# A change to a kernel

A Trainium2 kernel in Tile for eight cores. Each change is traced through the code before it is run; then its result is given, and at the end why.

## The inputs

From the reference program:

~~~python
kernel_name = 'mk_adj_resnorm_d1_adj_r2_423bc6'
~~~

The reference program's inputs, by name, type and shape, before any split over the cores:

~~~text
x: bfloat16 [16, 512, 384]
adj: bfloat16 [16, 512, 512]
L0_gnn_wq: bfloat16 [384, 384]
L0_gnn_bq: bfloat16 [384]
L0_gnn_wk: bfloat16 [384, 384]
L0_gnn_bk: bfloat16 [384]
L0_gnn_wv: bfloat16 [384, 384]
L0_gnn_bv: bfloat16 [384]
L0_gnn_wo: bfloat16 [384, 384]
L0_gnn_bo: bfloat16 [384]
L0_gnn_w1: bfloat16 [384, 1536]
L0_gnn_b1: bfloat16 [1536]
L0_gnn_w2: bfloat16 [1536, 384]
L0_gnn_b2: bfloat16 [384]
L0_gnn_alpha1: bfloat16 [384]
L0_gnn_gamma1: bfloat16 [384]
L0_gnn_alpha2: bfloat16 [384]
L0_gnn_gamma2: bfloat16 [384]
~~~

## The kernel

This version passes the check below.

~~~python
from contextlib import ExitStack
from concourse import bass, mybir
from concourse.libnrt import PhysicalAddress, get_dma_mask_from_physical, logical_to_physical_core_id
from concourse.masks import make_identity
AF = mybir.ActivationFunctionType
ALU = mybir.AluOpType
BF = mybir.dt.bfloat16
F32 = mybir.dt.float32
ET = mybir.EngineType
NB = 2
N = 512
D = 384
H = 8
DH = 48
F = 1536
KC = D // 128
FB = F // 128
TB = N // 128
EPS = 1e-6
LN_EPS = 1e-5
SCALE = DH ** -0.5
P = "L0_gnn_"
def input_shard_spec():
    c = ("core_a", "core_b", "hbm")
    return {"x": (c, None, None), "adj": (c, None, None)}
def _phys(logical, node):
    return logical_to_physical_core_id(logical, node, trn_type="TRN2")
class Kernel:
    def __init__(self, tc, ins, out):
        self.tc, self.nc, self.ins, self.out = tc, tc.nc, ins, out
    def mm(self, name):
        return self.ps.tile([128, 512], F32, name=name, tag="mm", bufs=3)
    def mmb(self, name):
        return self.ps.tile([128, 512], BF, name=name, tag="mm", bufs=3)
    def load_inputs(self):
        nc, ins, c = self.nc, self.ins, self.const
        self.x = [c.tile([128, TB, D], BF, name=f"x{b}") for b in range(NB)]
        self.adj = [self.att.tile([128, TB, N], BF, name=f"adj{b}") for b in range(NB)]
        self.ident = c.tile([128, 128], BF, name="ident")
        warm = c.tile([128, N], BF, name="warm")
        nc.vector.memset(warm[:], 0.0)
        make_identity(nc, self.ident[:])
        q = nc.sync
        def lx(b):
            q.dma_start(out=self.x[b][:], in_=ins["x"][b].rearrange("(j p) d -> p j d", p=128))
        def la(b):
            q.dma_start(out=self.adj[b][:], in_=ins["adj"][b].rearrange("(j p) k -> p j k", p=128))
        def lw(name, kc, n, pool=None, **kw):
            t = (c if pool is None else pool).tile([128, kc, n], BF, name=name, **kw)
            q.dma_start(out=t[:], in_=ins[P + name].rearrange("(c p) n -> p c n", p=128))
            return t
        for j in range(0, TB, 2):
            q.dma_start(out=self.x[0][:, j:j + 2], in_=ins["x"][0].rearrange("(j p) d -> p j d", p=128)[:, j:j + 2])
        wq0 = lw("wq", KC, D, self.att)
        wk0 = lw("wk", KC, D, self.att)
        rows = c.tile([32, 128], BF, name="rows")
        nc.vector.memset(rows[:], 0.0)
        a = nc.scalar
        for i, nm in enumerate(("bq", "bk")):
            a.dma_start(
                out=rows[4 * i:4 * i + 4, :].rearrange("r (s e) -> r s e", s=2)[:, :, 0:DH],
                in_=ins[P + nm].rearrange("(r s e) -> r s e", s=2, e=DH),
            )
        a.dma_start(out=rows[8:20, :], in_=ins[P + "b1"].rearrange("(r e) -> r e", e=128))
        for i, nm in enumerate(("alpha1", "gamma1", "bv")):
            a.dma_start(out=rows[20 + 3 * i:23 + 3 * i, :], in_=ins[P + nm].rearrange("(r e) -> r e", e=128))
        la(0)
        self.wv = lw("wv", KC, D)
        self.wo = lw("wo", KC, D)
        bc = {}
        for nm in ("bo", "gamma2", "b2", "alpha2"):
            bc[nm] = c.tile([128, D], BF, name=nm + "_bc")
        self.bc = bc
        def lbc(*nms):
            for nm in nms:
                q.dma_start(out=bc[nm][:], in_=ins[P + nm][:].partition_broadcast(128))
        lx(1)
        la(1)
        lbc("bo", "gamma2", "b2", "alpha2")
        self.w1 = lw("w1", KC, F)
        self.w2 = lw("w2", FB, D)
        wp = self.mm("warm_ps")
        for _ in range(9):
            nc.tensor.matmul(wp[:], lhsT=warm[:, 0:128], rhs=warm[:], start=True, stop=True)
        self.wq = c.tile([128, KC, H, 64], BF, name="wqp")
        self.wk = c.tile([128, KC, H, 64], BF, name="wkp")
        nc.vector.memset(self.wq[:, :, :, DH:64], 0.0)
        nc.vector.memset(self.wk[:, :, :, DH:64], 0.0)
        for src, dst in ((wq0, self.wq), (wk0, self.wk)):
            nc.vector.tensor_copy(dst[:, :, :, 0:DH], src[:].rearrange("p c (h e) -> p c h e", e=DH))
        self.rows = rows
        self.cols = c.tile([128, 32], F32, name="cols")
        self.bvc = c.tile([128, KC], BF, name="bvc")
        self.nhalf = c.tile([128, TB], F32, name="nhalf")
        nc.vector.memset(self.nhalf[:], -0.5)
        self.ones = c.tile([128, 1], BF, name="ones")
        nc.vector.memset(self.ones[:], 1.0)
        self.chk = [c.tile([128, 9, TB], F32, name=f"chk{b}") for b in range(NB)]
        self.amin = [c.tile([128, 1], F32, name=f"amin{b}") for b in range(NB)]
        self.xT = [c.tile([128, KC, N], BF, name=f"xT{b}") for b in range(NB)]
        self.x1T = [c.tile([128, KC, N], BF, name=f"x1T{b}") for b in range(NB)]
        self.hT = [c.tile([128, FB, N], BF, name=f"hT{b}") for b in range(NB)]
        self.ctxT = [c.tile([128, KC, N], BF, name=f"ctxT{b}") for b in range(NB)]
        self.r = [c.tile([128, TB, D], BF, name=f"r{b}") for b in range(NB)]
        self.ctx = [c.tile([128, TB, D], BF, name=f"ctx{b}") for b in range(NB)]
        at = self.att
        self.qT = [at.tile([128, H // 2, N], BF, name=f"qT{b}") for b in range(NB)]
        self.kT = [at.tile([128, H // 2, N], BF, name=f"kT{b}") for b in range(NB)]
        self.expA = [at.tile([128, TB, N], BF, name=f"expA{b}") for b in range(NB)]
        self.va = [at.tile([128, TB, H, DH + 1], BF, name=f"va{b}") for b in range(NB)]
        for b in range(NB):
            nc.gpsimd.memset(self.va[b][:, :, :, DH:DH + 1], 1.0)
        self.Ps = {}
    def columns(self):
        nc = self.nc
        pr = self.mmb("rows_ps")
        nc.tensor.transpose(pr[:, 0:32], self.rows[:], self.ident[0:32, 0:32])
        nc.vector.tensor_copy(self.cols[:], pr[:, 0:32])
        nc.vector.tensor_copy(self.bvc[:], pr[:, 26:29])
    def consts_cb(self):
        nc, c = self.nc, self.const
        cp = self.mm("cb_ps")
        for k in range(KC):
            nc.tensor.matmul(cp[:, 0:D], lhsT=self.bvc[:, k:k + 1].to_broadcast([128, 128]), rhs=self.wo[:, k, :], start=k == 0, stop=k == KC - 1)
        self.cb = c.tile([128, D], BF, name="cb")
        nc.vector.tensor_add(self.cb[:], cp[:, 0:D], self.bc["bo"][:])
    def consts_xg(self, b):
        for t in range(TB):
            self.nc.gpsimd.tensor_add(self.x[b][:, t], self.x[b][:, t], self.bc["gamma2"][:])
    def xt(self, b, c):
        nc = self.nc
        p = self.mmb("xT_ps")
        for j in range(TB):
            nc.tensor.transpose(p[:, j * 128:(j + 1) * 128], self.x[b][:, j, c * 128:(c + 1) * 128], self.ident[:])
        i = nc.vector.tensor_copy(self.xT[b][:, c, :], p[:])
        if b == 0 and c == KC - 1:
            self.first = i
    def qk(self, b, hp, which=(0, 1)):
        nc = self.nc
        for i in which:
            w, dst, col = ((self.wq, self.qT[b], 0), (self.wk, self.kT[b], 4))[i]
            p = self.mm("qk_ps")
            for c in range(KC):
                nc.tensor.matmul(p[:], lhsT=w[:, c, 2 * hp:2 * hp + 2, :].rearrange("p h e -> p (h e)"), rhs=self.xT[b][:, c, :], start=c == 0, stop=c == KC - 1)
            bias = self.cols[:, col + hp:col + hp + 1]
            if col:
                nc.scalar.activation(dst[:, hp, :], p[:], AF.Identity, bias=bias)
            else:
                nc.vector.tensor_scalar(out=dst[:, hp, :], in0=p[:], scalar1=bias, scalar2=SCALE, op0=ALU.add, op1=ALU.mult)
    def adjt(self, b, kb):
        nc = self.nc
        p = self.mmb("adjT_ps")
        for j in range(TB):
            nc.tensor.transpose(p[:, j * 128:(j + 1) * 128], self.adj[b][:, j, kb * 128:(kb + 1) * 128], self.ident[:])
        nc.scalar.activation(self.expA[b][:, kb, :], p[:], AF.Exp, accum_out=self.chk[b][:, 8, kb:kb + 1])
    def v(self, b, t):
        nc = self.nc
        p = self.mm("v_ps")
        for c in range(KC):
            nc.tensor.matmul(p[:, 0:D], lhsT=self.xT[b][:, c, t * 128:(t + 1) * 128], rhs=self.wv[:, c, :], start=c == 0, stop=c == KC - 1)
        nc.vector.tensor_copy(self.va[b][:, t, :, 0:DH], p[:, 0:D].rearrange("p (h e) -> p h e", e=DH))
    def score(self, b, hp, kb):
        nc = self.nc
        s = self.ps.tile([128, 2, 512], F32, name="s", tag="s", bufs=2)
        for hh in range(2):
            r = slice(64 * hh, 64 * hh + DH)
            nc.tensor.matmul(s[:, hh, :], lhsT=self.kT[b][r, hp, kb * 128:(kb + 1) * 128], rhs=self.qT[b][r, hp, :], start=True, stop=True)
        e = self.att.tile([128, 2, N], BF, name="e", bufs=6)
        nc.scalar.activation(e[:], s[:], AF.Exp)
        pt = self.att.tile([128, 2, N], BF, name="pt", bufs=10)
        eng = nc.gpsimd if kb == 0 and (b, hp) != (0, 0) else nc.vector
        eng.tensor_mul(pt[:], e[:], self.expA[b][:, kb:kb + 1, :].to_broadcast([128, 2, N]))
        self.Ps[b, hp, kb] = pt
    def scores(self, b, hp):
        for kb in range(TB):
            self.score(b, hp, kb)
    def pv(self, b, hp, hh):
        nc = self.nc
        if hh == 0:
            self.pvt = self.ps.tile([128, 2, TB, DH + 1], F32, name="pv", tag="pv", bufs=1)
        pv = self.pvt
        if True:
            for t in range(TB):
                for i, kb in enumerate((1, 2, 0, 3)):
                    nc.tensor.matmul(pv[:, hh, t, :], lhsT=self.Ps[b, hp, kb][:, hh, t * 128:(t + 1) * 128], rhs=self.va[b][:, kb, 2 * hp + hh, :], start=i == 0, stop=i == TB - 1)
        if hh == 0:
            return
        rz = self.chk[b][:, 2 * hp:2 * hp + 2, :]
        nc.vector.reciprocal(rz, pv[:, :, :, DH])
        self.last_ctx = nc.vector.tensor_mul(
            self.ctx[b][:, :, 2 * hp * DH:(2 * hp + 2) * DH].rearrange("p t (s e) -> p t s e", s=2),
            pv[:, :, :, 0:DH].rearrange("p s t e -> p t s e"),
            rz.rearrange("p s t -> p t s").unsqueeze(3).to_broadcast([128, TB, 2, DH]),
        )
        if hp == H // 2 - 1:
            self.range_check(b)
    def adj_min(self, b):
        with self.tc.issue_after(self.last_ctx.ins):
            self._adj_min(b)
    def _adj_min(self, b):
        nc = self.nc
        src = self.adj[b][:].rearrange("p j k -> p (j k)")
        m = self.att.tile([128, 1024], BF, name="adjm", bufs=1)
        n = 1024
        while n >= 64:
            i = nc.vector.tensor_tensor(out=m[:, 0:n], in0=src[:, 0:n], in1=src[:, n:2 * n], op=ALU.min)
            src = m[:]
            n //= 2
        nc.vector.tensor_reduce(out=self.amin[b][:], in_=m[:, 0:64], axis=mybir.AxisListType.X, op=ALU.min)
    def range_check(self, b):
        nc, sm = self.nc, self.sm
        hi = sm.tile([128, 1], F32, name="rzhi", bufs=2)
        lo = sm.tile([128, 1], F32, name="rzlo", bufs=2)
        t = [sm.tile([128, 1], F32, name=f"rt{i}", bufs=2) for i in range(2)]
        self.okm = sm.tile([128, 1], BF, name="okm", bufs=2)
        rz = self.chk[b][:].rearrange("p h t -> p (h t)")
        nc.vector.tensor_reduce(out=hi[:], in_=rz, axis=mybir.AxisListType.X, op=ALU.max)
        nc.vector.tensor_reduce(out=lo[:], in_=rz, axis=mybir.AxisListType.X, op=ALU.min)
        nc.vector.tensor_scalar(out=t[0][:], in0=hi[:], scalar1=1e13, scalar2=None, op0=ALU.is_le)
        nc.vector.scalar_tensor_tensor(out=t[1][:], in0=lo[:], scalar=1e-30, in1=t[0][:], op0=ALU.is_ge, op1=ALU.mult)
        nc.vector.scalar_tensor_tensor(out=self.okm[:], in0=self.amin[b][:], scalar=-32.0, in1=t[1][:], op0=ALU.is_ge, op1=ALU.mult)
    def safe_flag(self, b):
        nc = self.nc
        cnt = self.const.tile([1, 1], mybir.dt.int32, name=f"cnt{b}")
        p = self.mm("ok_ps")
        nc.tensor.matmul(p[0:1, 0:1], lhsT=self.okm[:], rhs=self.ones[:], start=True, stop=True)
        nc.vector.tensor_copy(cnt[:], p[0:1, 0:1])
        return cnt
    def exact_attn(self, b):
        nc = self.nc
        qT = self.qT[b][:].rearrange("p g n -> p (g n)")
        kT = self.kT[b][:].rearrange("p g n -> p (g n)")
        va = self.va[b][:].rearrange("p t h e -> p t (h e)")
        with self.tc.For_i(0, H // 2, 1) as i:
            qh = self.att.tile([128, N], BF, name="xq", bufs=1)
            kh = self.att.tile([128, N], BF, name="xk", bufs=1)
            vh = self.att.tile([128, TB, 2 * (DH + 1)], BF, name="xv", bufs=1)
            nc.vector.tensor_copy(qh[:], qT[:, bass.ds(i * N, N)])
            nc.vector.tensor_copy(kh[:], kT[:, bass.ds(i * N, N)])
            nc.vector.tensor_copy(vh[:], va[:, :, bass.ds(i * (2 * (DH + 1)), 2 * (DH + 1))])
            for hh in range(2):
                r = slice(64 * hh, 64 * hh + DH)
                for t in range(TB):
                    s = self.mm("xs_ps")
                    nc.tensor.matmul(s[:], lhsT=qh[r, t * 128:(t + 1) * 128], rhs=kh[r, :], start=True, stop=True)
                    sc = self.att.tile([128, N], F32, name="xsc", bufs=1)
                    nc.vector.tensor_add(sc[:], s[:], self.adj[b][:, t, :])
                    nm = self.sm.tile([128, 1], F32, name="xnm", bufs=2)
                    nc.vector.tensor_reduce(out=nm[:], in_=sc[:], axis=mybir.AxisListType.X, op=ALU.max, negate=True)
                    e = self.att.tile([128, N], BF, name="xe", bufs=1)
                    nc.scalar.activation(e[:], sc[:], AF.Exp, bias=nm[:, 0:1])
                    pp = self.mmb("xp_ps")
                    for kb in range(TB):
                        nc.tensor.transpose(pp[:, kb * 128:(kb + 1) * 128], e[:, kb * 128:(kb + 1) * 128], self.ident[:])
                    pT = self.att.tile([128, N], BF, name="xpT", bufs=1)
                    nc.vector.tensor_copy(pT[:], pp[:])
                    o = self.mm("xo_ps")
                    for kb in range(TB):
                        nc.tensor.matmul(o[:, 0:DH + 1], lhsT=pT[:, kb * 128:(kb + 1) * 128], rhs=vh[:, kb, hh * (DH + 1):(hh + 1) * (DH + 1)], start=kb == 0, stop=kb == TB - 1)
                    rz = self.sm.tile([128, 1], F32, name="xrz", bufs=2)
                    nc.vector.reciprocal(rz[:], o[:, DH:DH + 1])
                    nc.vector.tensor_scalar_mul(self.ctx[b][:, t, bass.ds(i * (2 * DH) + hh * DH, DH)], o[:, 0:DH], rz[:, 0:1])
    def fallback(self, b, cnt, redo=None):
        flag = self.nc.values_load(cnt[:], min_val=0, max_val=128)
        with self.tc.If(flag < 128, preferred_fallthrough_block=False):
            self.exact_attn(b)
            if redo:
                redo()
    def rstd(self, ss, n, scale, eps, name):
        nc = self.nc
        v = self.sm.tile([128, TB], F32, name=name + "v", bufs=2)
        o = self.sm.tile([128, TB], F32, name=name + "o", bufs=2)
        nc.vector.tensor_scalar(out=v[:, 0:n], in0=ss, scalar1=scale, scalar2=eps, op0=ALU.mult, op1=ALU.add)
        nc.gpsimd.tensor_tensor(out=o[:, 0:n], in0=v[:, 0:n], in1=self.nhalf[:, 0:n], op=ALU.pow)
        return o
    def ctxt(self, b, c):
        nc = self.nc
        p = self.mmb("ctxT_ps")
        for t in range(TB):
            nc.tensor.transpose(p[:, t * 128:(t + 1) * 128], self.ctx[b][:, t, c * 128:(c + 1) * 128], self.ident[:])
        nc.vector.tensor_copy(self.ctxT[b][:, c, :], p[:])
    def wo_mm(self, b, t):
        nc, r, ctxT = self.nc, self.r[b], self.ctxT[b]
        if t % 2 == 0:
            self.ss = self.sm.tile([128, 2], F32, name="ss", bufs=2)
        junk = self.act.tile([128, D], BF, name="junk", tag="junk", bufs=1)
        p = self.mm("wo_ps")
        tok = slice(t * 128, (t + 1) * 128)
        for c in range(KC):
            nc.tensor.matmul(p[:, 0:D], lhsT=ctxT[:, c, tok], rhs=self.wo[:, c, :], start=c == 0, stop=False, skip_group_check=True)
        for c in range(KC):
            nc.tensor.matmul(p[:, c * 128:(c + 1) * 128], lhsT=self.xT[b][:, c, tok], rhs=self.ident[:], start=False, stop=c == KC - 1, skip_group_check=True)
        nc.vector.tensor_add(r[:, t], p[:, 0:D], self.cb[:])
        nc.scalar.activation(junk[:], r[:, t], AF.Square, accum_out=self.ss[:, t % 2:t % 2 + 1])
        if t % 2:
            rs = self.rstd(self.ss[:], 2, 1.0 / D, EPS, "rs1")
            for i in range(2):
                nc.vector.tensor_scalar_mul(r[:, t - 1 + i], r[:, t - 1 + i], rs[:, i:i + 1])
    def x1t(self, b):
        nc = self.nc
        for c in range(KC):
            p = self.mmb("x1T_ps")
            for t in range(TB):
                nc.tensor.transpose(p[:, t * 128:(t + 1) * 128], self.r[b][:, t, c * 128:(c + 1) * 128], self.ident[:])
            nc.vector.tensor_scalar(out=self.x1T[b][:, c, :], in0=p[:], scalar1=self.cols[:, 20 + c:21 + c], scalar2=self.cols[:, 23 + c:24 + c], op0=ALU.mult, op1=ALU.add)
    def ffn1(self, b, f):
        nc = self.nc
        p = self.mm("f1_ps")
        for c in range(KC):
            nc.tensor.matmul(p[:], lhsT=self.w1[:, c, f * 128:(f + 1) * 128], rhs=self.x1T[b][:, c, :], start=c == 0, stop=c == KC - 1)
        nc.scalar.activation(self.hT[b][:, f, :], p[:], AF.Silu, bias=self.cols[:, 8 + f:9 + f])
    def ffn2(self, b, t, y):
        nc = self.nc
        hT = self.hT[b]
        junk = self.act.tile([128, D], BF, name="junk2", tag="junk", bufs=1)
        p = self.mm("f2_ps")
        tok = slice(t * 128, (t + 1) * 128)
        for f in range(FB):
            nc.tensor.matmul(p[:, 0:D], lhsT=hT[:, f, tok], rhs=self.w2[:, f, :], start=f == 0, stop=False, skip_group_check=True)
        for c in range(KC):
            nc.tensor.matmul(p[:, c * 128:(c + 1) * 128], lhsT=self.x1T[b][:, c, tok], rhs=self.ident[:], start=False, stop=c == KC - 1, skip_group_check=True)
        r2 = self.act.tile([128, D], BF, name="r2", bufs=2)
        nc.vector.tensor_add(r2[:], p[:, 0:D], self.bc["b2"][:])
        ss = self.sm.tile([128, 1], F32, name="ss2", bufs=2)
        nc.scalar.activation(junk[:], r2[:], AF.Square, accum_out=ss[:])
        rs = self.rstd(ss[:], 1, 1.0 / D, EPS, "rs2")
        y0 = self.act.tile([128, D], BF, name="y0", bufs=2)
        nc.vector.scalar_tensor_tensor(out=y0[:], in0=r2[:], scalar=rs[:, 0:1], in1=self.bc["alpha2"][:], op0=ALU.mult, op1=ALU.mult)
        nc.vector.tensor_add(y0[:], y0[:], self.x[b][:, t])
        st = self.sm.tile([128, 6], F32, name="st", bufs=2)
        mv = self.sm.tile([128, 2], F32, name="mv", bufs=2)
        nc.vector.bn_stats(out=st[:], in_=y0[:])
        nc.vector.bn_aggr(out=mv[:], in_=st[:])
        rs3 = self.rstd(mv[:, 1:2], 1, 1.0, LN_EPS, "rs3")
        nc.vector.tensor_scalar(out=y, in0=y0[:], scalar1=mv[:, 0:1], scalar2=rs3[:, 0:1], op0=ALU.subtract, op1=ALU.mult)
def kernel(tc, ins, outs):
    nc = tc.nc
    out = outs[0]
    pieces = [(0, 0, 2), (0, 2, 4)] + [(1, t, t + 1) for t in range(TB)]
    with (
        tc.sbuf_pool(name="const", bufs=1) as const,
        tc.sbuf_pool(name="act", bufs=1) as act,
        tc.sbuf_pool(name="sm", bufs=1) as sm,
        tc.psum_pool(name="ps", bufs=1) as ps,
        ExitStack() as stack,
    ):
        k = Kernel(tc, ins, out)
        k.const, k.act, k.sm, k.ps = const, act, sm, ps
        pid = nc.sync.partition_id()
        y = [const.tile([128, e - s, D], BF, name=f"y{i}") for i, (b, s, e) in enumerate(pieces)]
        attpool = tc.sbuf_pool(name="att", bufs=1)
        k.att = attpool.__enter__()
        k.load_inputs()
        scratch = sm.tile([128, 1], F32, name="scratch")
        def redo():
            for c in range(KC):
                k.ctxt(1, c)
            nc.scalar.activation(scratch[:], k.cols[:, 0:1], AF.Silu)
        def q(b, hp):
            return lambda: k.qk(b, hp, [0])
        def kk(b, hp):
            return lambda: k.qk(b, hp, [1])
        def adjt(b, kb):
            return lambda: k.adjt(b, kb)
        def v(b, t):
            return lambda: k.v(b, t)
        def pv(b, hp, hh):
            return lambda: k.pv(b, hp, hh)
        def xt(b, c):
            return lambda: k.xt(b, c)
        def amin(b):
            return lambda: k.adj_min(b)
        def wo(b, t):
            return lambda: k.wo_mm(b, t)
        def ctxt(b, c):
            return lambda: k.ctxt(b, c)
        def f1(b, f):
            return lambda: k.ffn1(b, f)
        def flag(b):
            def go():
                k.cnt = k.safe_flag(b)
            return go
        def fall(b, r=None):
            return lambda: k.fallback(b, k.cnt, r)
        def x1t(b):
            return lambda: k.x1t(b)
        windows = [
            [[adjt(0, 1), q(0, 1)], [adjt(0, 2), kk(0, 1)], [adjt(0, 3), v(0, 0)], [v(0, 1)]],
            [[q(0, 2)], [kk(0, 2), v(0, 2)], [v(0, 3), pv(0, 0, 0)], [pv(0, 0, 1), xt(1, 0)]],
            [[q(0, 3), amin(0)], [kk(0, 3), xt(1, 1)], [pv(0, 1, 0), xt(1, 2)], [pv(0, 1, 1), adjt(1, 0)]],
            [[q(1, 0), adjt(1, 1)], [kk(1, 0), adjt(1, 2)], [pv(0, 2, 0), v(1, 0)], [pv(0, 2, 1), adjt(1, 3)]],
            [[q(1, 1), amin(1)], [kk(1, 1), v(1, 1)], [v(1, 2), pv(0, 3, 0)], [pv(0, 3, 1), v(1, 3)]],
            [[q(1, 2)], [kk(1, 2), k.consts_cb], [flag(0), pv(1, 0, 0)], [pv(1, 0, 1), fall(0), ctxt(0, 0), ctxt(0, 1)]],
            [[q(1, 3), ctxt(0, 2)], [kk(1, 3)], [wo(0, 0), pv(1, 1, 0)], [pv(1, 1, 1), wo(0, 1)]],
            [[wo(0, 2)], [wo(0, 3)], [ctxt(1, 0), pv(1, 2, 0)], [pv(1, 2, 1), ctxt(1, 1)]],
        ]
        tail = [
            x1t(0), f1(0, 0), pv(1, 3, 0), pv(1, 3, 1), f1(0, 1), f1(0, 2), flag(1), ctxt(1, 2), f1(0, 3), f1(0, 4), fall(1, redo),
            wo(1, 0), wo(1, 1), f1(0, 5), wo(1, 2), wo(1, 3), f1(0, 6), f1(0, 7), f1(0, 8), f1(0, 9), x1t(1), f1(0, 10), f1(0, 11),
        ]
        for c in range(KC):
            k.xt(0, c)
        k.columns()
        with tc.manual_schedule(engines={ET.PE}):
            k.qk(0, 0)
            k.adjt(0, 0)
            for i, w in enumerate(windows):
                for kb in range(TB):
                    k.score(i // 4, i % 4, kb)
                    for step in w[kb]:
                        step()
            for step in tail:
                step()
        k.consts_xg(0)
        k.consts_xg(1)
        attpool.__exit__(None, None, None)
        rxpool = stack.enter_context(tc.sbuf_pool(name="rxp", bufs=1))
        rx = [rxpool.tile([128, 7, e - s, D], BF, name=f"rx{i}") for i, (b, s, e) in enumerate(pieces)]
        with tc.collective(replica_groups=[list(range(8))], shared_outs=[t[:] for t in rx], sems=len(pieces)) as cc:
            def send(i, first=False):
                for arm in tc.SwitchCoreId([ET.Pool], n=256):
                    r = arm.logical % 8
                    base = arm.logical - r
                    if r == 0:
                        if first:
                            cc.wait_entry_barrier(synchronizes=[t[:] for t in rx])
                        continue
                    dp = _phys(base, arm.node_id_4)
                    pa = PhysicalAddress.from_phys(dp)
                    mask = get_dma_mask_from_physical(arm.pa.phys, dp)
                    cc.remote_dma(rx[i][:, r - 1], y[i][:], remote_sem=cc.sems[i], pid=pa.pnc, routing_id=pa.rid, dma_engine_mask=mask)
            for i in range(2):
                k.ffn2(0, 2 * i, y[i][:, 0])
                k.ffn2(0, 2 * i + 1, y[i][:, 1])
                send(i, first=i == 0)
            for f in range(FB):
                k.ffn1(1, f)
            for t in range(TB):
                k.ffn2(1, t, y[2 + t][:, 0])
                send(2 + t)
            for arm in tc.SwitchCoreId([ET.Pool], n=256):
                if arm.logical % 8:
                    continue
                inc = sum(
                    get_dma_mask_from_physical(_phys(arm.logical + s, arm.node_id_4), arm.pa.phys).bit_count()
                    for s in range(1, 8)
                )
                for i in range(len(pieces)):
                    cc.wait_inc(cc.sems[i], inc, acquire=[rx[i][:]])
        o4 = out.rearrange("(r b) (j p) d -> b p r j d", b=NB, p=128)
        for kk in tc.Switch({ET.SP: pid}, n=8):
            if kk:
                continue
            for i, (b, s, e) in enumerate(pieces):
                for j in range(s, e):
                    nc.sync.dma_start(out=o4[b, :, 0, j], in_=y[i][:, j - s])
                    nc.sync.dma_start(out=o4[b, :, 1:8, j], in_=rx[i][:, :, j - s])
~~~

## The check

Each version is built for the chip and then run in the instruction-level simulator with its race detector on. The run must end, and the outputs must be finite and agree with the reference within bounds. A version can fail by a data race, a semaphore race, a deadlock, NaN or inf, wrong values, a read of memory that it has not written, or a refusal by the build. The simulator fills memory that was never written with NaN and refuses most reads of bytes that still belong to an earlier tile. Tile gives a tile its slot at its first write; tiles of one tag take their slots in the order in which the code first writes them, while other ready work may be reordered; a deadlock over slots is found when the kernel is built.

## Change 1, to the kernel above

~~~diff
--- before.py
+++ after.py
@@ -35,7 +35,8 @@
     def load_inputs(self):
         nc, ins, c = self.nc, self.ins, self.const
         self.x = [c.tile([128, TB, D], BF, name=f"x{b}") for b in range(NB)]
-        self.adj = [self.att.tile([128, TB, N], BF, name=f"adj{b}") for b in range(NB)]
+        self.adjT = [self.att.tile([128, TB, N], BF, name=f"adjT{b}") for b in range(NB)]
+        self.xT = [c.tile([128, KC, N], BF, name=f"xT{b}") for b in range(NB)]
         self.ident = c.tile([128, 128], BF, name="ident")
         warm = c.tile([128, N], BF, name="warm")
         nc.vector.memset(warm[:], 0.0)
@@ -44,7 +45,7 @@
         def lx(b):
             q.dma_start(out=self.x[b][:], in_=ins["x"][b].rearrange("(j p) d -> p j d", p=128))
         def la(b):
-            q.dma_start(out=self.adj[b][:], in_=ins["adj"][b].rearrange("(j p) k -> p j k", p=128))
+            q.dma_start_transpose(out=self.adjT[b][:], in_=ins["adj"][b])
         def lw(name, kc, n, pool=None, **kw):
             t = (c if pool is None else pool).tile([128, kc, n], BF, name=name, **kw)
             q.dma_start(out=t[:], in_=ins[P + name].rearrange("(c p) n -> p c n", p=128))
@@ -68,15 +69,17 @@
         self.wv = lw("wv", KC, D)
         self.wo = lw("wo", KC, D)
         bc = {}
-        for nm in ("bo", "gamma2", "b2", "alpha2"):
+        for nm in ("bo", "gamma2", "b2", "alpha2", "alpha1", "gamma1"):
             bc[nm] = c.tile([128, D], BF, name=nm + "_bc")
         self.bc = bc
         def lbc(*nms):
             for nm in nms:
                 q.dma_start(out=bc[nm][:], in_=ins[P + nm][:].partition_broadcast(128))
+        lbc("bo")
+        q.dma_start_transpose(out=self.xT[1][:], in_=ins["x"][1])
+        la(1)
         lx(1)
-        la(1)
-        lbc("bo", "gamma2", "b2", "alpha2")
+        lbc("gamma2", "alpha1", "gamma1", "b2", "alpha2")
         self.w1 = lw("w1", KC, F)
         self.w2 = lw("w2", FB, D)
         wp = self.mm("warm_ps")
@@ -95,12 +98,14 @@
         nc.vector.memset(self.nhalf[:], -0.5)
         self.ones = c.tile([128, 1], BF, name="ones")
         nc.vector.memset(self.ones[:], 1.0)
-        self.chk = [c.tile([128, 9, TB], F32, name=f"chk{b}") for b in range(NB)]
+        self.chk = [c.tile([128, 34], F32, name=f"chk{b}") for b in range(NB)]
         self.amin = [c.tile([128, 1], F32, name=f"amin{b}") for b in range(NB)]
-        self.xT = [c.tile([128, KC, N], BF, name=f"xT{b}") for b in range(NB)]
         self.x1T = [c.tile([128, KC, N], BF, name=f"x1T{b}") for b in range(NB)]
         self.hT = [c.tile([128, FB, N], BF, name=f"hT{b}") for b in range(NB)]
         self.ctxT = [c.tile([128, KC, N], BF, name=f"ctxT{b}") for b in range(NB)]
+        self.g1b2 = c.tile([128, D], BF, name="g1b2")
+        self.xr = [c.tile([128, TB, D], BF, name=f"xr{b}") for b in range(NB)]
+        self.u = self.xr
         self.r = [c.tile([128, TB, D], BF, name=f"r{b}") for b in range(NB)]
         self.ctx = [c.tile([128, TB, D], BF, name=f"ctx{b}") for b in range(NB)]
         at = self.att
@@ -110,7 +115,7 @@
         self.va = [at.tile([128, TB, H, DH + 1], BF, name=f"va{b}") for b in range(NB)]
         for b in range(NB):
             nc.gpsimd.memset(self.va[b][:, :, :, DH:DH + 1], 1.0)
-        self.Ps = {}
+        self.Ps, self.es = {}, {}
     def columns(self):
         nc = self.nc
         pr = self.mmb("rows_ps")
@@ -124,6 +129,15 @@
             nc.tensor.matmul(cp[:, 0:D], lhsT=self.bvc[:, k:k + 1].to_broadcast([128, 128]), rhs=self.wo[:, k, :], start=k == 0, stop=k == KC - 1)
         self.cb = c.tile([128, D], BF, name="cb")
         nc.vector.tensor_add(self.cb[:], cp[:, 0:D], self.bc["bo"][:])
+    def consts_xr(self, b):
+        for t in range(TB):
+            self.nc.gpsimd.tensor_add(self.xr[b][:, t], self.x[b][:, t], self.cb[:])
+    def consts_g1b2(self):
+        self.nc.gpsimd.tensor_add(self.g1b2[:], self.bc["gamma1"][:], self.bc["b2"][:])
+    def resid(self, b, t):
+        nc = self.nc
+        nc.vector.tensor_mul(self.u[b][:, t], self.r[b][:, t], self.bc["alpha1"][:])
+        nc.vector.tensor_add(self.u[b][:, t], self.u[b][:, t], self.g1b2[:])
     def consts_xg(self, b):
         for t in range(TB):
             self.nc.gpsimd.tensor_add(self.x[b][:, t], self.x[b][:, t], self.bc["gamma2"][:])
@@ -143,16 +157,13 @@
             for c in range(KC):
                 nc.tensor.matmul(p[:], lhsT=w[:, c, 2 * hp:2 * hp + 2, :].rearrange("p h e -> p (h e)"), rhs=self.xT[b][:, c, :], start=c == 0, stop=c == KC - 1)
             bias = self.cols[:, col + hp:col + hp + 1]
-            if col:
+            if col and (b, hp) not in ((1, 0), (1, 1)):
                 nc.scalar.activation(dst[:, hp, :], p[:], AF.Identity, bias=bias)
             else:
-                nc.vector.tensor_scalar(out=dst[:, hp, :], in0=p[:], scalar1=bias, scalar2=SCALE, op0=ALU.add, op1=ALU.mult)
-    def adjt(self, b, kb):
-        nc = self.nc
-        p = self.mmb("adjT_ps")
-        for j in range(TB):
-            nc.tensor.transpose(p[:, j * 128:(j + 1) * 128], self.adj[b][:, j, kb * 128:(kb + 1) * 128], self.ident[:])
-        nc.scalar.activation(self.expA[b][:, kb, :], p[:], AF.Exp, accum_out=self.chk[b][:, 8, kb:kb + 1])
+                nc.vector.tensor_scalar(out=dst[:, hp, :], in0=p[:], scalar1=bias, scalar2=1.0 if col else SCALE, op0=ALU.add, op1=ALU.mult)
+    def expa(self, b, half):
+        r = slice(2 * half, 2 * half + 2)
+        self.nc.scalar.activation(self.expA[b][:, r, :], self.adjT[b][:, r, :], AF.Exp, accum_out=self.chk[b][:, 32 + half:33 + half])
     def v(self, b, t):
         nc = self.nc
         p = self.mm("v_ps")
@@ -167,13 +178,13 @@
             nc.tensor.matmul(s[:, hh, :], lhsT=self.kT[b][r, hp, kb * 128:(kb + 1) * 128], rhs=self.qT[b][r, hp, :], start=True, stop=True)
         e = self.att.tile([128, 2, N], BF, name="e", bufs=6)
         nc.scalar.activation(e[:], s[:], AF.Exp)
+        self.es[b, hp, kb] = e
+    def mult(self, b, hp, kb):
+        nc = self.nc
         pt = self.att.tile([128, 2, N], BF, name="pt", bufs=10)
-        eng = nc.gpsimd if kb == 0 and (b, hp) != (0, 0) else nc.vector
-        eng.tensor_mul(pt[:], e[:], self.expA[b][:, kb:kb + 1, :].to_broadcast([128, 2, N]))
+        eng = nc.gpsimd if kb == 0 and (b, hp) not in ((0, 0), (1, 3)) else nc.vector
+        eng.tensor_mul(pt[:], self.es[b, hp, kb][:], self.expA[b][:, kb:kb + 1, :].to_broadcast([128, 2, N]))
         self.Ps[b, hp, kb] = pt
-    def scores(self, b, hp):
-        for kb in range(TB):
-            self.score(b, hp, kb)
     def pv(self, b, hp, hh):
         nc = self.nc
         if hh == 0:
@@ -185,21 +196,16 @@
                     nc.tensor.matmul(pv[:, hh, t, :], lhsT=self.Ps[b, hp, kb][:, hh, t * 128:(t + 1) * 128], rhs=self.va[b][:, kb, 2 * hp + hh, :], start=i == 0, stop=i == TB - 1)
         if hh == 0:
             return
-        rz = self.chk[b][:, 2 * hp:2 * hp + 2, :]
+        rz = self.chk[b][:, 8 * hp:8 * hp + 8].rearrange("p (s t) -> p s t", s=2)
         nc.vector.reciprocal(rz, pv[:, :, :, DH])
         self.last_ctx = nc.vector.tensor_mul(
             self.ctx[b][:, :, 2 * hp * DH:(2 * hp + 2) * DH].rearrange("p t (s e) -> p t s e", s=2),
             pv[:, :, :, 0:DH].rearrange("p s t e -> p t s e"),
             rz.rearrange("p s t -> p t s").unsqueeze(3).to_broadcast([128, TB, 2, DH]),
         )
-        if hp == H // 2 - 1:
-            self.range_check(b)
     def adj_min(self, b):
-        with self.tc.issue_after(self.last_ctx.ins):
-            self._adj_min(b)
-    def _adj_min(self, b):
-        nc = self.nc
-        src = self.adj[b][:].rearrange("p j k -> p (j k)")
+        nc = self.nc
+        src = self.adjT[b][:].rearrange("p j k -> p (j k)")
         m = self.att.tile([128, 1024], BF, name="adjm", bufs=1)
         n = 1024
         while n >= 64:
@@ -213,7 +219,7 @@
         lo = sm.tile([128, 1], F32, name="rzlo", bufs=2)
         t = [sm.tile([128, 1], F32, name=f"rt{i}", bufs=2) for i in range(2)]
         self.okm = sm.tile([128, 1], BF, name="okm", bufs=2)
-        rz = self.chk[b][:].rearrange("p h t -> p (h t)")
+        rz = self.chk[b][:]
         nc.vector.tensor_reduce(out=hi[:], in_=rz, axis=mybir.AxisListType.X, op=ALU.max)
         nc.vector.tensor_reduce(out=lo[:], in_=rz, axis=mybir.AxisListType.X, op=ALU.min)
         nc.vector.tensor_scalar(out=t[0][:], in0=hi[:], scalar1=1e13, scalar2=None, op0=ALU.is_le)
@@ -222,6 +228,7 @@
     def safe_flag(self, b):
         nc = self.nc
         cnt = self.const.tile([1, 1], mybir.dt.int32, name=f"cnt{b}")
+        self.range_check(b)
         p = self.mm("ok_ps")
         nc.tensor.matmul(p[0:1, 0:1], lhsT=self.okm[:], rhs=self.ones[:], start=True, stop=True)
         nc.vector.tensor_copy(cnt[:], p[0:1, 0:1])
@@ -231,6 +238,8 @@
         qT = self.qT[b][:].rearrange("p g n -> p (g n)")
         kT = self.kT[b][:].rearrange("p g n -> p (g n)")
         va = self.va[b][:].rearrange("p t h e -> p t (h e)")
+        adj = self.att.tile([128, TB, N], BF, name="xadj", bufs=1)
+        nc.sync.dma_start(out=adj[:], in_=self.ins["adj"][b].rearrange("(j p) k -> p j k", p=128))
         with self.tc.For_i(0, H // 2, 1) as i:
             qh = self.att.tile([128, N], BF, name="xq", bufs=1)
             kh = self.att.tile([128, N], BF, name="xk", bufs=1)
@@ -244,7 +253,7 @@
                     s = self.mm("xs_ps")
                     nc.tensor.matmul(s[:], lhsT=qh[r, t * 128:(t + 1) * 128], rhs=kh[r, :], start=True, stop=True)
                     sc = self.att.tile([128, N], F32, name="xsc", bufs=1)
-                    nc.vector.tensor_add(sc[:], s[:], self.adj[b][:, t, :])
+                    nc.vector.tensor_add(sc[:], s[:], adj[:, t, :])
                     nm = self.sm.tile([128, 1], F32, name="xnm", bufs=2)
                     nc.vector.tensor_reduce(out=nm[:], in_=sc[:], axis=mybir.AxisListType.X, op=ALU.max, negate=True)
                     e = self.att.tile([128, N], BF, name="xe", bufs=1)
@@ -287,15 +296,15 @@
         p = self.mm("wo_ps")
         tok = slice(t * 128, (t + 1) * 128)
         for c in range(KC):
-            nc.tensor.matmul(p[:, 0:D], lhsT=ctxT[:, c, tok], rhs=self.wo[:, c, :], start=c == 0, stop=False, skip_group_check=True)
-        for c in range(KC):
-            nc.tensor.matmul(p[:, c * 128:(c + 1) * 128], lhsT=self.xT[b][:, c, tok], rhs=self.ident[:], start=False, stop=c == KC - 1, skip_group_check=True)
-        nc.vector.tensor_add(r[:, t], p[:, 0:D], self.cb[:])
+            nc.tensor.matmul(p[:, 0:D], lhsT=ctxT[:, c, tok], rhs=self.wo[:, c, :], start=c == 0, stop=c == KC - 1)
+        nc.vector.tensor_add(r[:, t], p[:, 0:D], self.xr[b][:, t])
         nc.scalar.activation(junk[:], r[:, t], AF.Square, accum_out=self.ss[:, t % 2:t % 2 + 1])
-        if t % 2:
-            rs = self.rstd(self.ss[:], 2, 1.0 / D, EPS, "rs1")
-            for i in range(2):
-                nc.vector.tensor_scalar_mul(r[:, t - 1 + i], r[:, t - 1 + i], rs[:, i:i + 1])
+    def wo_rs(self, b):
+        self.rs = self.rstd(self.ss[:], 2, 1.0 / D, EPS, "rs1")
+    def wo_sc(self, b, h):
+        r = self.r[b]
+        for i in range(2):
+            self.nc.vector.tensor_scalar_mul(r[:, 2 * h + i], r[:, 2 * h + i], self.rs[:, i:i + 1])
     def x1t(self, b):
         nc = self.nc
         for c in range(KC):
@@ -316,11 +325,9 @@
         p = self.mm("f2_ps")
         tok = slice(t * 128, (t + 1) * 128)
         for f in range(FB):
-            nc.tensor.matmul(p[:, 0:D], lhsT=hT[:, f, tok], rhs=self.w2[:, f, :], start=f == 0, stop=False, skip_group_check=True)
-        for c in range(KC):
-            nc.tensor.matmul(p[:, c * 128:(c + 1) * 128], lhsT=self.x1T[b][:, c, tok], rhs=self.ident[:], start=False, stop=c == KC - 1, skip_group_check=True)
+            nc.tensor.matmul(p[:, 0:D], lhsT=hT[:, f, tok], rhs=self.w2[:, f, :], start=f == 0, stop=f == FB - 1)
         r2 = self.act.tile([128, D], BF, name="r2", bufs=2)
-        nc.vector.tensor_add(r2[:], p[:, 0:D], self.bc["b2"][:])
+        nc.vector.tensor_add(r2[:], p[:, 0:D], self.u[b][:, t])
         ss = self.sm.tile([128, 1], F32, name="ss2", bufs=2)
         nc.scalar.activation(junk[:], r2[:], AF.Square, accum_out=ss[:])
         rs = self.rstd(ss[:], 1, 1.0 / D, EPS, "rs2")
@@ -356,63 +363,61 @@
             for c in range(KC):
                 k.ctxt(1, c)
             nc.scalar.activation(scratch[:], k.cols[:, 0:1], AF.Silu)
+        def L(f, *args):
+            return lambda: f(*args)
         def q(b, hp):
-            return lambda: k.qk(b, hp, [0])
+            return L(k.qk, b, hp, [0])
         def kk(b, hp):
-            return lambda: k.qk(b, hp, [1])
-        def adjt(b, kb):
-            return lambda: k.adjt(b, kb)
+            return L(k.qk, b, hp, [1])
         def v(b, t):
-            return lambda: k.v(b, t)
+            return L(k.v, b, t)
         def pv(b, hp, hh):
-            return lambda: k.pv(b, hp, hh)
-        def xt(b, c):
-            return lambda: k.xt(b, c)
-        def amin(b):
-            return lambda: k.adj_min(b)
-        def wo(b, t):
-            return lambda: k.wo_mm(b, t)
-        def ctxt(b, c):
-            return lambda: k.ctxt(b, c)
+            return L(k.pv, b, hp, hh)
         def f1(b, f):
-            return lambda: k.ffn1(b, f)
+            return L(k.ffn1, b, f)
         def flag(b):
             def go():
                 k.cnt = k.safe_flag(b)
             return go
         def fall(b, r=None):
             return lambda: k.fallback(b, k.cnt, r)
-        def x1t(b):
-            return lambda: k.x1t(b)
+        amin, wo, wors, wosc, ctxt, x1t = [
+            (lambda f: (lambda *a: L(f, *a)))(f) for f in (k.adj_min, k.wo_mm, k.wo_rs, k.wo_sc, k.ctxt, k.x1t)
+        ]
+        xr, xg, ea, u, g1b2, cb = [
+            (lambda f: (lambda *a: L(f, *a)))(f) for f in (k.consts_xr, k.consts_xg, k.expa, k.resid, k.consts_g1b2, k.consts_cb)
+        ]
         windows = [
-            [[adjt(0, 1), q(0, 1)], [adjt(0, 2), kk(0, 1)], [adjt(0, 3), v(0, 0)], [v(0, 1)]],
-            [[q(0, 2)], [kk(0, 2), v(0, 2)], [v(0, 3), pv(0, 0, 0)], [pv(0, 0, 1), xt(1, 0)]],
-            [[q(0, 3), amin(0)], [kk(0, 3), xt(1, 1)], [pv(0, 1, 0), xt(1, 2)], [pv(0, 1, 1), adjt(1, 0)]],
-            [[q(1, 0), adjt(1, 1)], [kk(1, 0), adjt(1, 2)], [pv(0, 2, 0), v(1, 0)], [pv(0, 2, 1), adjt(1, 3)]],
-            [[q(1, 1), amin(1)], [kk(1, 1), v(1, 1)], [v(1, 2), pv(0, 3, 0)], [pv(0, 3, 1), v(1, 3)]],
-            [[q(1, 2)], [kk(1, 2), k.consts_cb], [flag(0), pv(1, 0, 0)], [pv(1, 0, 1), fall(0), ctxt(0, 0), ctxt(0, 1)]],
+            [[ea(0, 1), q(0, 1)], [kk(0, 1)], [v(0, 0), v(0, 1)], [v(0, 2)]],
+            [[q(0, 2), v(0, 3)], [kk(0, 2)], [pv(0, 0, 0), cb()], [pv(0, 0, 1), xr(0)]],
+            [[q(0, 3), amin(0)], [kk(0, 3)], [pv(0, 1, 0), q(1, 0)], [pv(0, 1, 1), ea(1, 0)]],
+            [[kk(1, 0)], [q(1, 1), ea(1, 1)], [pv(0, 2, 0), v(1, 0)], [pv(0, 2, 1), amin(1)]],
+            [[kk(1, 1), xr(1)], [v(1, 1)], [pv(0, 3, 0), v(1, 2)], [pv(0, 3, 1), v(1, 3)]],
+            [[q(1, 2)], [kk(1, 2)], [flag(0), pv(1, 0, 0)], [pv(1, 0, 1), fall(0), ctxt(0, 0), ctxt(0, 1)]],
             [[q(1, 3), ctxt(0, 2)], [kk(1, 3)], [wo(0, 0), pv(1, 1, 0)], [pv(1, 1, 1), wo(0, 1)]],
-            [[wo(0, 2)], [wo(0, 3)], [ctxt(1, 0), pv(1, 2, 0)], [pv(1, 2, 1), ctxt(1, 1)]],
+            [[wors(0), wo(0, 2)], [wosc(0, 0), wo(0, 3)], [ctxt(1, 0), wors(0), pv(1, 2, 0)], [pv(1, 2, 1), wosc(0, 1), ctxt(1, 1)]],
         ]
         tail = [
-            x1t(0), f1(0, 0), pv(1, 3, 0), pv(1, 3, 1), f1(0, 1), f1(0, 2), flag(1), ctxt(1, 2), f1(0, 3), f1(0, 4), fall(1, redo),
-            wo(1, 0), wo(1, 1), f1(0, 5), wo(1, 2), wo(1, 3), f1(0, 6), f1(0, 7), f1(0, 8), f1(0, 9), x1t(1), f1(0, 10), f1(0, 11),
+            x1t(0), f1(0, 0), pv(1, 3, 0), pv(1, 3, 1), f1(0, 1), f1(0, 2), g1b2(), flag(1), ctxt(1, 2), f1(0, 3), f1(0, 4), xg(0), fall(1, redo),
+            wo(1, 0), wo(1, 1), f1(0, 5), wors(1), wo(1, 2), wosc(1, 0), wo(1, 3), f1(0, 6), wors(1), u(0, 0), f1(0, 7), wosc(1, 1), u(0, 1), f1(0, 8),
+            f1(0, 9), x1t(1), f1(0, 10), f1(0, 11), u(0, 2), u(0, 3), xg(1),
         ]
         for c in range(KC):
             k.xt(0, c)
         k.columns()
-        with tc.manual_schedule(engines={ET.PE}):
+        with tc.manual_schedule(engines={ET.PE, ET.DVE, ET.Activation, ET.Pool}):
             k.qk(0, 0)
-            k.adjt(0, 0)
+            k.expa(0, 0)
             for i, w in enumerate(windows):
                 for kb in range(TB):
                     k.score(i // 4, i % 4, kb)
                     for step in w[kb]:
                         step()
+                    k.mult(i // 4, i % 4, kb)
             for step in tail:
                 step()
-        k.consts_xg(0)
-        k.consts_xg(1)
+        for t in range(TB):
+            k.resid(1, t)
         attpool.__exit__(None, None, None)
         rxpool = stack.enter_context(tc.sbuf_pool(name="rxp", bufs=1))
         rx = [rxpool.tile([128, 7, e - s, D], BF, name=f"rx{i}") for i, (b, s, e) in enumerate(pieces)]
~~~

### Trace

1. The hunks in order.
- `load_inputs`: `adj` tiles become `adjT` [128,4,512] in `att`, `xT` is created earlier, `la` becomes `q.dma_start_transpose`, and `xT[1]` is loaded by a transposing DMA. `bc` gains `alpha1` and `gamma1`.
- `chk` becomes [128,34]; `g1b2`, `xr` and the alias `u` are new, and `es` is added.
- `consts_xr`, `consts_g1b2` and `resid` are new.
- `qk`: two of the k projections go to DVE with `scalar2=1.0`. `adjt` is replaced by `expa`.
- `score` is split into `score` and `mult`; `pv` no longer calls `range_check`; `adj_min` loses `issue_after`.
- `safe_flag` calls `range_check`; `exact_attn` loads `xadj` itself.
- `wo_mm` loses its identity matmuls and is split into `wo_mm`, `wo_rs`, `wo_sc`; `ffn2` adds `u`.
- The windows and tail are rewritten; manual order now covers PE, DVE, Activation and Pool.

2. Transposing DMA. The element wanted by `expa` is adj[q, kb*128+p] at [p, kb, q]. The removed code put `self.adj[b][:, j, kb*128:...]` transposed into columns `j*128`, which is that layout. `adjT` is 128 × 4 × 512 from 512 × 512, and `xT[1]` is 128 × 3 × 512 from 512 × 384. The Trainium skill's DMA page asks for HWDGE, SBUF destination, 2-byte dtype and partitions in multiples of 16: `q = nc.sync`, tiles in SBUF, BF, 128. The source must be bf16 already, because a plain SP DMA into a BF tile cannot cast. How the builder splits a 3-D output is not printed; the shapes fit the chunked reading.

3. Can two transpose streams meet, which that same page says corrupts silently? All three transposes are issued from `q`, so there is one stream. The collective's remote writes come far later, and Tile serializes transposes against remote sends. Closed.

4. Who writes `xT`? `xT[0]` is written by `k.xt(0, c)` for c = 0..2 before the manual block; `xT[1]` by the DMA, traced before `q(1, 0)`. The x1 DMA now serves `xr(1)` and `xg(1)`. Each name has a writer.

5. `chk` columns. `8*hp:8*hp+8` for hp = 0, 1, 3 gives 0–7, 8–15, 24–31. `32 + half` gives 32 and 33. All 34 are written before `range_check` reduces the whole row: `ea(0, 1)` in window 0, `pv(0, 3, 1)` in window 4, `flag(0)` in window 5. For b=1, `ea(1, 0)` and `ea(1, 1)` are in windows 2 and 3, and `flag(1)` follows `pv(1, 3, 1)` in the tail. `amin(0)` and `amin(1)` are in windows 2 and 3. No unwritten column is read.

6. Does a manual order read something not yet produced? `mult(0,0,0)` needs expA block 0, from `expa(0, 0)`; `mult(0,0,2)` needs block 2, from `ea(0, 1)` two slots earlier. `v(0, 3)` is in window 1 slot 0, and `pv(0, 0, 0)` in slot 2. `v(1, 3)` is in window 4, and `pv(1, 0, 0)` in window 5. Projections: `q(1, 0)` is in window 2, `kk(1, 0)` in window 3, score (1,0) in window 4; `q(1, 3)` and `kk(1, 3)` in window 6, used in 7. Middle case: `ctxt(1, 1)` reads ctx columns 128–255, which need hp 1 and hp 2 (192–287); `pv(1, 2, 1)` precedes it in the same list. `ctxt(1, 2)` follows `pv(1, 3, 1)`.

7. Slots: can the four fixed orders close a cycle? Tag `e` has 6 slots and each tile is read by its `mult` at the end of its own slot; at most one or two are open. Tag `pt` has 10. In window 1 slot 3, `pv(0, 0, 1)` is traced with 4 old tiles and 3 new, making 7; after it the 4 are free. The last peak is 4 + 3 in window 7. Tag `pv` has one slot: each pair hh=0, hh=1 is traced with no other pair between. Tag `mm` has three, and every tile is consumed in the function that makes it. Each slot's last reader is therefore earlier in the trace than the write that reuses it, and all fixed engines follow trace order. DMA inputs on SP wait on nothing from the manual block, except `xadj` inside the If. No cycle.

8. PSUM: `mm` 3 banks, `s` 2 × 2, `pv` 392 × 4 = 1568 bytes, one bank. Eight in all, unchanged. Accumulation in `wo_mm` now runs `start=c == 0` to `stop=c == KC - 1` in one group; `ffn2` likewise to FB − 1. The groups are complete.

9. The split of `wo_mm`. `self.ss` is renewed at even t. `wo(0, 0)`, `wo(0, 1)`, then `wors(0)` reads that ss before `wo(0, 2)` replaces it; `wosc(0, 0)` uses that `self.rs`. Then `wo(0, 3)`, `wors(0)`, `wosc(0, 1)`. For b=1: `wors(1)` before `wo(1, 2)`, `wosc(1, 0)` before the second `wors(1)`, `wosc(1, 1)` after. Both halves use their own statistics.

10. Alias `self.u = self.xr`. Does `resid` overwrite xr before `wo_mm` reads it? `u(0, 0)` is in the tail after `wo(1, 3)`, while `wo(0, 0)` ran in window 6, on the same manual DVE order. `resid(1, t)` comes after the block, depends on r[1] and u[1] by tracked accesses, and `wo(1, t)` is traced earlier. The scaled r is used because `wosc(0, 1)` and `wosc(1, 1)` precede. `g1b2()` precedes the first `u`. Closed by trace order.

11. Values. r = wo product + (x + cb), as before with one more bf16 rounding. u = r·alpha1 + gamma1 + b2 matches x1 + b2, which the removed `x1T` identity matmuls supplied. `xg(0)` changes x[0] only after `xr(0)` and `xt(0, c)`; `xg(1)` after `xr(1)`. k with `scalar2=1.0` equals the Identity form.

12. Engines. `consts_xr`, `consts_g1b2` and `consts_xg` on Pool touch only SBUF. `mult` on Pool reads SBUF `e` and `expA`. DVE `tensor_add(r, p, xr)` has one PSUM input. `expa` reads and writes SBUF with a [128,1] fp32 accumulator. All start at partition 0. Legal.

13. Fallback. `xadj` is written by a plain DMA before `For_i`, in the layout `adj[:, t, :]` reads. `ctxt(0, *)` follows `fall(0)`; `redo` repeats all three ctxt for b=1, and `wo(1, 0)` follows. `self.adj` has no reader left.

14. const: about 111,264 with 8,448 of new bc, g1b2 and xr. act 3,840, sm about 1,120. att: adjT 8,192, wq/wk 4,608, qT/kT/expA 24,576, va 6,272, e 12,288, pt 20,480, adjm 2,048, exact tiles 6,944, xadj 4,096, making 89,504. Total about 205,728 against about 208 KiB. It fits with about 7 KB spare. `rxp` at 43,008 replaces att afterwards.

15. Weighing. No step reached a fault. The riskiest new accesses are the 3-D transposing DMA, whose form fits the stated constraints, and the `u`/`xr` alias, closed by `wo(1, 3)` and the window order standing before every `u`. What remains is the builder's treatment of the transposed output shape and the modest space margin. The forecast is that the version passes.

Verdict before the run: it passes the check (chance of passing: 82 in 100).

### Result

The version passed the check.

## Why change 1 passed

A near version read memory that it had not written, or went out of bounds:

~~~text
concourse.bass_interp.WorkerFailure: Worker process crashed during simulation: 1 (exit code 1), 2 (exit code 1), 3 (exit code 1), 4 (exit code 1), 5 (exit code 1), 6 (exit code 1), 7 (exit code 1), 8 (exit code 1)
Worker 1 raised RuntimeError: Attempt to read data for sbuf tensor ss_1071 (id: 178) accessed memory that's partially uninitialized
(The other workers' errors are in this exception's `raised`, and on stderr.)
~~~

From that version to this one:

~~~diff
--- before.py
+++ after.py
@@ -396,5 +396,5 @@
             [[q(1, 2)], [kk(1, 2)], [flag(0), pv(1, 0, 0)], [pv(1, 0, 1), fall(0), ctxt(0, 0), ctxt(0, 1)]],
             [[q(1, 3), ctxt(0, 2)], [kk(1, 3)], [wo(0, 0), pv(1, 1, 0)], [pv(1, 1, 1), wo(0, 1)]],
-            [[wo(0, 2), wors(0)], [wosc(0, 0), wo(0, 3)], [ctxt(1, 0), wors(0), pv(1, 2, 0)], [pv(1, 2, 1), wosc(0, 1), ctxt(1, 1)]],
+            [[wors(0), wo(0, 2)], [wosc(0, 0), wo(0, 3)], [ctxt(1, 0), wors(0), pv(1, 2, 0)], [pv(1, 2, 1), wosc(0, 1), ctxt(1, 1)]],
         ]
         tail = [
~~~

The version holds most narrowly where `wo_mm` was split. `wo_mm` makes a new `self.ss` [128, 2] at every even t, and each call fills one column through `accum_out=self.ss[:, t % 2:t % 2 + 1]`. `wo_rs` reads `self.ss[:]`, both columns, of whichever tile the Python attribute names when the step is traced. In the old code the `if t % 2:` inside `wo_mm` made that safe. After the split only the step order does.

The line that keeps it right is `[[wors(0), wo(0, 2)], ...`: `wors(0)` is traced while `self.ss` is still the tile filled by `wo(0, 0)` and `wo(0, 1)`, and `wo(0, 2)` then takes a fresh one.

The near version had `[wo(0, 2), wors(0)]`. There `wo(0, 2)` had already replaced `self.ss` and written only column 0, so `wors(0)` read column 1 of a tile whose second column `wo(0, 3)` had not yet filled. The message names this: `ss_1071` "partially uninitialized". The rule comes from the message and the stated check: a VectorE read of never-written SBUF bytes, as here, is refused. In the tail, `wors(1), wo(1, 2)` already has the safe order.

On a chip. No chip run of this version is shown, and a pass in the simulator leaves that open.

The trace in hindsight. Step 9 decided it: it found that `wors(0)` reads ss before `wo(0, 2)` replaces it, the exact point on which the near version failed. The closing step names other places as riskiest, though step 9 holds the deciding check.

Step 7's bound "at most one or two are open" for `e` holds but is loose: each `mult` follows its `score` in the same slot, so in trace order never more than one is open. Its "every tile is consumed in the function that makes it" for `mm` overlooks `warm_ps`, which nothing reads; its matmuls are its only accesses, so the slot argument stands. Its "4 old tiles and 3 new, making 7" recounts correctly, since `mult` of slot 3 comes after `pv(0, 0, 1)`.

Steps 2 and 15 left the 3-D output of `dma_start_transpose` to an unprinted builder; the pass settles that layout in the simulator. It also settles that the space fits.

Step 11 credits the removed identity matmuls of `ffn2` with x1 + b2. They supplied x1 alone; b2 came from the old `tensor_add` with `self.bc["b2"]`. The sum it compares is still right.

To carry over. When a function that renews a tile held in an attribute is split into steps, check for each reading step which tile the attribute names at that point of the trace, and that every column read has been written.
